# A change to a kernel

A Trainium2 kernel in Tile. Each change is traced through the code before it is run; then its result is given, and at the end why.

## The inputs

From the reference program:

~~~python
kernel_name = 'mk_conv_seq_d2_conv_nchw512_56f4fe'
~~~

The reference program's inputs, by name, type and shape:

~~~text
x: float32 [4, 512, 64, 64]
L0_conv_wq: float32 [512, 512]
L0_conv_wk: float32 [512, 512]
L0_conv_wv: float32 [512, 512]
L0_conv_dw_kernel: float32 [1536, 1, 5, 5]
L0_conv_pw_kernel: float32 [1536, 8, 1, 1]
L0_conv_proj_kernel: float32 [512, 1024, 1, 1]
L0_conv_bn_gamma: float32 [512]
L0_conv_bn_beta: float32 [512]
L0_conv_bn_mean: float32 [512]
L0_conv_bn_var: float32 [512]
L1_conv_w_branch: float32 [4, 128, 512]
L1_conv_b_branch: float32 [4, 128]
L1_conv_bn_gamma: float32 [4, 128]
L1_conv_bn_beta: float32 [4, 128]
L1_conv_w_att1: float32 [64, 512]
L1_conv_b_att1: float32 [64]
L1_conv_w_att2: float32 [512, 64]
L1_conv_b_att2: float32 [512]
L1_conv_w_fuse: float32 [512, 512]
L1_conv_b_fuse: float32 [512]
L1_conv_ln_gamma: float32 [512]
L1_conv_ln_beta: float32 [512]
~~~

## The kernel

This version passes the check below. Parts that the changes do not touch are left out, as marked.

~~~python
from contextlib import ExitStack
import concourse.bass as bass
import concourse.tile as tile
from concourse import mybir
from concourse.bass import ts
from concourse._compat import with_exitstack
F32 = mybir.dt.float32
AF = mybir.ActivationFunctionType
ALU = mybir.AluOpType
AX = mybir.AxisListType
B, C, H, W = 4, 512, 64, 64
N = H * W
P = 128
NCH = C // P
NG = 4
NJ = N // 512
WB = W + 2
KEY, VALUE, QUERY = range(3)
(V_BNG, V_BNB, V_BNM, V_BNV, V_BRB, V_BRG, V_BRBETA, V_ATT2, V_LNG, V_LNB, V_FB) = range(11)
NV = 11
ATT_EPS = 1e-15
BN0_EPS = 1e-5
BN1_SCALE = 1.0 / (1.0 + 1e-5) ** 0.5
SOBEL_EPS = 1e-8
LN_EPS = 1e-6
HB, WH = H // 2, W // 2
STRIPS = [(half, k) for half in range(2) for k in range(4)]
KV_ORDER = (1, 0, 2, 3, 4, 5, 6, 7)
Q_ORDER = (6, 7, 5, 4, 3, 2, 1, 0)
OUT_STRIPS = [(half, u, row) for half in range(2) for u in range(2) for row in range(2)]
BLOCKS = [(dx, dy) for dx in (0, -1, 1) for dy in (0, -1, 1)]
VROW = (W + 4) * 66
PATCH = 4 * 8 * 66
CONST = {}
_at = 0
for _name, _n in (("ident", P), ("bdmask", P), ("hmask", 32), ("spread", P), ("csum", P), ("jmask", 4), ("esel", 8)):
    CONST[_name] = slice(_at, _at + _n)
    _at += _n
NCONST = _at
SHARE_Y, SHARE_E, SHARE_F = 90.0, 450.0, 100.0
WAIT_Y, WAIT_E, WAIT_F = 32.0, 16.0, 26.0
FILL_Y, FILL_F = 6.9, 2.95
FILL_FIRST, FILL_ATT = 34.0, 18.0
ALONE = 10
FILL_EACH = ((NCH * NJ - ALONE) * FILL_Y + 40 * FILL_F - FILL_FIRST - FILL_ATT) / (4 * NJ // 2 - 1)
LEFT_E = 14.0
T_PROJ, T_TURN, T_SCORES, T_CONV, T_CORR, T_SMALL = 3.4, 0.5, 0.3, 9.6, 1.0, 0.9
WORK, VALS = 18, 3
def _span(d, n):
    return max(0, -d), n - max(0, d)
@with_exitstack
def conv_seq_kernel(
    ctx: ExitStack, tc, x, wqkv, dpk, wtab, proj, projc, pwk, bn0, consts, vec, watt1, batt1, watt2, wbr, wfuse, out
):
    nc = tc.nc
    const = ctx.enter_context(tc.tile_pool(name="const", bufs=1))
    small = ctx.enter_context(tc.tile_pool(name="small", bufs=2))
    psum = ctx.enter_context(tc.tile_pool(name="psum", bufs=4, space=bass.MemoryType.PSUM))
    dram = ctx.enter_context(tc.tile_pool(name="dram", bufs=2, space=bass.MemoryType.DRAM))
    front = ctx.enter_context(ExitStack())
    keep = front.enter_context(tc.tile_pool(name="keep", bufs=1))
    xst = front.enter_context(tc.tile_pool(name="xst", bufs=5))
    mini = front.enter_context(tc.tile_pool(name="mini", bufs=2))
    gw = front.enter_context(tc.tile_pool(name="gw", bufs=2))
    vals = front.enter_context(tc.tile_pool(name="vals", bufs=VALS))
    work = front.enter_context(tc.tile_pool(name="work", bufs=WORK))
    ctx.enter_context(tc.manual_schedule(engines={mybir.EngineType.PE}))
    def work_tile(name, n=512):
        return work.tile([P, 512], F32, tag="w", name=name)[:, :n]
    def ps_tile(name):
        return psum.tile([P, 512], F32, tag="ps", name=name)
    def quad_tiles(name):
        return [psum.tile([P, 512], F32, tag="quad", name=name) for _ in range(4)]
    def squares(ap):
        return ap.rearrange("p (b r x c) -> p r c x b", b=8, r=2, c=2)
    def every(ap, c):
        return ap.rearrange("p (n c) -> p c n", c=4)[:, c, :]
    def rows(ap, width=W):
        return ap.rearrange("p (r c) -> p r c", c=width)
    consts_sb = const.tile([P, NCONST], F32, name="consts_sb")
    table = {name: consts_sb[:, at] for name, at in CONST.items()}
    ident, bdmask, hmask, spread = table["ident"], table["bdmask"], table["hmask"], table["spread"]
    vec_sb = const.tile([P, NV, 4], F32, name="vec_sb")
    batt1_sb = const.tile([64, 1], F32, name="batt1_sb")
    def const_col(name, value):
        t = const.tile([P, 1], F32, name=name)
        nc.gpsimd.memset(t, value)
        return t
# ... lines 89 to 92 left out
    ones = const.tile([P, P], F32, name="ones")
    nc.gpsimd.memset(ones, 1.0)
    inps = {}
    for t in (KEY, QUERY):
        inps[t] = keep.tile([P, 4, HB + 2, WH], F32, name=f"inp{t}")
# ... lines 98 to 100 left out
    for n in range(3):
        vt = keep.tile([P, 4, 4, 33], F32, name=f"vt{n}")
        nc.gpsimd.memset(vt, 1.0)
        vts.append(vt)
    near = [dram.tile([2, H + 4, W + 4, 66], F32, name=f"near{n}", bufs=1) for n in range(2)]
    mixed = dram.tile([NG, P, C], F32, name="mixed", bufs=1)
    def near_border(v):
        zeros = vals.tile([P, PATCH], F32, name="zeros", tag="vals")
        nc.gpsimd.memset(zeros, 0.0)
        for at in (0, W + 2):
            for half in (v[0], v[1]):
                nc.sync.dma_start(
                    out=half[:, at : at + 2, :].rearrange("r x d -> r (x d)"), in_=zeros[0 : H + 4, 0:132]
                )
                nc.sync.dma_start(
                    out=half[at : at + 2, :, :].rearrange("r x d -> x r d"),
                    in_=zeros[0 : W + 4, 0:132].rearrange("p (r d) -> p r d", r=2),
                )
    inv0 = const.tile([P, 4], F32, name="inv0")
    shift0 = const.tile([P, 4], F32, name="shift0")
    inv0_row = const.tile([P, C], F32, name="inv0_row")
    scale1 = const.tile([P, 4], F32, name="scale1")
    shift1 = const.tile([P, 4], F32, name="shift1")
    fbias = const.tile([P, 4], F32, name="fbias")
# ... lines 125 to 142 left out
    def center_bias():
        fb_ps = ps_tile("fb_ps")
        nc.tensor.matmul(fb_ps[:, 0:4], lhsT=ones, rhs=vec_sb[:, V_FB, :], start=True, stop=True)
        fb_mean = const.tile([P, 1], F32, name="fb_mean")
        nc.vector.tensor_reduce(fb_mean, fb_ps[:, 0:4], AX.X, ALU.add)
        nc.vector.tensor_scalar(fb_mean, fb_mean, 1.0 / C, None, ALU.mult)
        nc.vector.tensor_scalar(fbias, vec_sb[:, V_FB, :], fb_mean, None, ALU.subtract)
    ys = [dram.tile([4, P, WB, WB], F32, name=f"y{n}", bufs=1) for n in range(2)]
    zero_row = const.tile([P, NCH, WB], F32, name="zero_row")
    nc.gpsimd.memset(zero_row, 0.0)
    def border(y):
        for r in (0, H + 1):
            nc.sync.dma_start(out=y[:, :, r, :].rearrange("c p w -> p c w"), in_=zero_row)
    xs = {}
    first = ExitStack()
    x_first = first.enter_context(tc.tile_pool(name="x_first", bufs=12, side="right"))
    class Group:
        def __init__(self, b, heads, cheads, folded, g):
            self.b, self.heads, self.cheads, self.folded, self.g = b, heads, cheads, folded, g
            self.near_dram = near[(NG * b + g) % 2]
            self.w, self.mat = {}, {}
            self.strip, self.rq, self.held, self.conv, self.near = {}, {}, {}, {}, {}
            self.nears = iter([(half, jp, b) for half in range(2) for jp in range(2) for b in range(2)])
        def load_w(self, t):
            self.w[t] = gw.tile([P, NCH, P], F32, name="w_sb", tag="w_sb", bufs=3)
            nc.sync.dma_start(out=self.w[t], in_=wqkv[self.g, t])
        def load_mat(self, t):
            dp = gw.tile([P, 4, 44], F32, name="dp_sb", tag="dp_sb", bufs=2)
            nc.sync.dma_start(out=dp, in_=dpk[self.g, t // QUERY])
            self.mat[t] = gw.tile([P, 4, 36, 8], F32, name="mat", tag="mat")
            nc.gpsimd.tensor_tensor(
                self.mat[t],
                dp[:, :, 0:36].unsqueeze(3).to_broadcast([P, 4, 36, 8]),
                dp[:, :, 36:44].unsqueeze(2).to_broadcast([P, 4, 36, 8]),
                ALU.mult,
            )
        def load_x(self, j):
            xs[self.b, j] = []
            for n in range(2):
                pool = x_first if self.b == 0 and j not in Q_ORDER[:2] else xst
                xt = pool.tile([P, 2, 512], F32, name="xt", tag="xt")
                nc.sync.dma_start(out=xt, in_=x[self.b, j, :, 2 * n : 2 * n + 2, :])
                xs[self.b, j] += [xt[:, 0, :], xt[:, 1, :]]
# ... lines 186 to 189 left out
            ps = ps_tile("proj")
# ... lines 191 to 196 left out
            s = work_tile("strip")
            nc.scalar.copy(s, ps)
            if t == QUERY:
                self.rq[j] = work_tile("rq")
# ... lines 201 to 207 left out
        def values(self, j):
            half, k = STRIPS[j]
            ps = ps_tile("val")
            for c in range(4):
                for n in range(NCH):
                    nc.tensor.matmul(
                        ps[:, ts(c, P)], lhsT=every(xs[self.b, j][n], c), rhs=self.w[VALUE][:, n, :],
                        start=(n == 0), stop=(n == NCH - 1),
                    )
            if self.b and j not in Q_ORDER[:2]:
                del xs[self.b, j]
            vt = vts[KV_ORDER.index(j) % 3]
            nc.vector.tensor_copy(
                vt.rearrange("p c q d -> p (c q) d")[:, :, 0:32], ps.rearrange("p (a d) -> p a d", d=32)
            )
            row, col = divmod(k, 2)
            for jp in range(2):
                nc.sync.dma_start(
                    out=self.near_dram[
                        jp, 2 + row + 32 * half : 2 + row + 32 * half + 32 : 2, 2 + col : 2 + col + W : 2, :
                    ].rearrange("r (x c) d -> r x c d", c=4),
                    in_=vt[:, :, 2 * jp : 2 * jp + 2, :].rearrange("p c q d -> p c (q d)"),
                )
        def turn(self, j):
            kt_ps = ps_tile("tr")
            for c in range(4):
                nc.tensor.transpose(kt_ps[:, ts(c, P)], every(self.strip[j], c), ident)
            kt = work_tile("kt")
            nc.scalar.activation(kt, kt_ps, AF.Relu)
            self.held[j] = kt, vts[KV_ORDER.index(j) % 3]
            del self.strip[j]
        def scores(self, j):
# ... lines 240 to 247 left out
            if j == KV_ORDER[0]:
                self.s = mini.tile([P, 33], F32, name="s_sb")
# ... lines 250 to 252 left out
            if j == KV_ORDER[-1]:
                self.ks = mini.tile([P, 32], F32, name="ks_sb")
                nc.vector.tensor_scalar(self.ks, hmask, self.s[:, 32:33], None, ALU.mult)
                self.sb = mini.tile([P, 4, 32], F32, name="sbd", bufs=1)
# ... lines 257 to 260 left out
        def fold_turn(self):
            t_ps = ps_tile("st")
            nc.tensor.transpose(t_ps[:, 0:P], self.sb.rearrange("p q d -> p (q d)"), ident)
            self.st = mini.tile([P, P], F32, name="stt", bufs=1)
            nc.scalar.copy(self.st, t_ps[:, 0:P])
            self.p = work_tile("p")
            nc.sync.dma_start(out=self.p, in_=proj[self.g])
        def fold(self):
            ps = ps_tile("fold")
            nc.tensor.matmul(ps, lhsT=self.st, rhs=self.p, start=True, stop=True)
            f = work_tile("f")
            nc.vector.tensor_mul(f, ps, inv0_row)
            nc.sync.dma_start(out=self.folded[0, :, self.g, :], in_=f)
        def invert(self, den):
            rec = work_tile("rec")
            nc.vector.tensor_scalar(rec, den, ATT_EPS, None, ALU.add)
            nc.vector.reciprocal(rec, rec)
            return rec
        def denominators(self, half):
            den = ps_tile("den")
            for k in range(4):
                nc.tensor.matmul(
                    den[32 * k : 32 * k + 32, :], lhsT=self.ks, rhs=self.rq[4 * half + k], start=True, stop=True
                )
            self.rec = self.invert(den)
        def spread_out(self, rec):
            banks = quad_tiles("over")
            for k in range(4):
                q = slice(32 * k, 32 * k + 32)
                nc.tensor.matmul(banks[k], lhsT=spread[q, :], rhs=rec[q, :], start=True, stop=True)
            return banks
        def divide(self, half):
            banks = self.spread_out(self.rec)
            for k in range(4):
                q = work_tile("q")
                nc.vector.tensor_mul(q, self.rq.pop(4 * half + k), banks[k])
                row, col = divmod(k, 2)
                nc.sync.dma_start(
                    out=self.heads[half, :, row, :, self.g, col, :].rearrange("u p x -> p u x"),
                    in_=q.rearrange("p (u x) -> p u x", u=2),
                )
        def convolve(self, t, half):
            banks = quad_tiles("cv")
            for n, (dx, dy) in enumerate(BLOCKS):
                c0, c1 = _span(dx, WH)
                at = 4 * (3 * (dx + 1) + dy + 1)
                r0 = 1 + 16 * half + dy
                for j in range(4):
                    for i in range(4):
                        q = slice(32 * i, 32 * i + 32)
                        nc.tensor.matmul(
                            rows(banks[i], WH)[32 * j : 32 * j + 32, :, c0:c1],
                            lhsT=self.mat[t][q, j, at : at + 4, :],
                            rhs=inps[t][q, j, r0 : r0 + 16, c0 + dx : c1 + dx],
                            start=(n == 0), stop=(n == len(BLOCKS) - 1),
                        )
            outs = []
            for i in range(4):
                o = work_tile("co")
                if t == KEY:
                    if half == 0 and i == 0:
                        self.ksum = mini.tile([P, 4, 4], F32, name="ksum")
                    for r in range(2):
                        nc.scalar.activation(
                            o.rearrange("p (r c x b) -> p r c x b", r=2, c=2, b=8)[:, r], squares(banks[i])[:, r],
                            AF.Relu, accum_out=self.ksum[:, 2 * half + r, i : i + 1],
                        )
                else:
                    nc.scalar.activation(o, banks[i], AF.Relu)
                outs.append(o)
            self.conv[t] = outs
        def conv_turn(self, half, i):
            kt_ps = ps_tile("ctr")
            for c in range(4):
                nc.tensor.transpose(kt_ps[:, ts(c, P)], self.conv[KEY][i][:, ts(c, P)], ident)
            kt = work_tile("ckt")
            nc.scalar.copy(kt, kt_ps)
            self.held["c", i] = kt
        def load_near(self, count):
            for _ in range(count):
                half, jp, b = at = next(self.nears, (None,) * 3)
                if half is not None:
                    self.near[at] = vals.tile([P, PATCH], F32, name="near", tag="vals")
                    for part in range(2):
                        v = self.near_dram[jp, 4 * (8 * half + b), 32 * part]
                        nc.sync.dma_start(
                            out=self.near[at][64 * part : 64 * part + 64, :],
                            in_=bass.AP(v.tensor, v.offset, [[4 * 66, 8], [VROW, 32], [1, 8 * 66]]),
                        )
        def correlate(self, half, jp, step):
            if step == 0:
                self.banks = [psum.tile([P, 512], F32, tag="quad", name="corr") for _ in range(2)]
            b, r = step // 2, step % 2
            v = self.near[half, jp, b].rearrange("p (r x d) -> p r x d", r=4, x=8)
            r0, r1 = (2 * r, 4) if b == 0 else (0, 2 + 2 * r)
            w0 = 4 * b + r0 - 2 * r
            for n in (2 * r, 2 * r + 1):
                c0 = 2 * (n % 2)
                for jj in range(2):
                    for i in range(4):
                        at = P * n + 32 * (2 * jp + jj)
                        nc.tensor.matmul(
                            self.banks[jj][32 * i : 32 * i + 32, 48 * w0 : 48 * (w0 + r1 - r0)],
                            lhsT=self.held["c", i][:, at : at + 32],
                            rhs=v[:, r0:r1, c0 : c0 + 6, 33 * jj + 8 * i : 33 * jj + 8 * i + 8],
                            start=(b == 0 and n == 0), stop=(b == 1 and n == 3),
                        )
            if step == 3:
                self.weigh(half, jp)
            if step % 2:
                del self.near[half, jp, b]
                self.load_near(1)
        def weigh(self, half, jp):
            if half == 0 and jp == 0:
                self.ct = mini.tile([P, 2, 4, 8], F32, name="ct", bufs=1)
            for n in range(2):
                w = work_tile("weighed", 288)
                nc.vector.tensor_mul(w, self.banks[n][:, 0:288], self.wtab[:, 2 * jp + n, :])
                nc.vector.tensor_reduce(
                    self.ct[:, half, 2 * jp + n, :], w.rearrange("p (a d) -> p d a", d=8), AX.X, ALU.add
                )
        def load_wtab(self):
            self.wtab = gw.tile([P, 4, 288], F32, name="wtab_sb", tag="wtab_sb", bufs=1)
            nc.sync.dma_start(out=self.wtab, in_=wtab[self.g])
        def load_pc(self):
            self.pc = work_tile("pc")
            if self.b:
                nc.sync.dma_start(out=self.pc, in_=mixed[self.g])
            else:
                self.rest = work_tile("projc")
                nc.sync.dma_start(out=self.rest, in_=projc[self.g])
                self.pw = mini.tile([P, 8], F32, name="pw")
                nc.sync.dma_start(out=self.pw, in_=pwk[self.g])
        def mix(self):
            if self.b:
                return
            pwb = mini.tile([P, 16, 8], F32, name="pwb", bufs=1)
            nc.vector.tensor_mul(
                pwb, bdmask.rearrange("p (h d) -> p h d", d=8), self.pw.unsqueeze(1).to_broadcast([P, 16, 8])
            )
            ps = ps_tile("mix")
            nc.tensor.matmul(ps, lhsT=pwb.rearrange("p h d -> p (h d)"), rhs=self.rest, start=True, stop=True)
            nc.scalar.copy(self.pc, ps)
            nc.sync.dma_start(out=mixed[self.g], in_=self.pc)
        def conv_sums(self):
            total = mini.tile([P, 4], F32, name="ktotal")
            nc.vector.tensor_reduce(total, self.ksum.rearrange("p a i -> p i a"), AX.X, ALU.add)
            ps = ps_tile("ksum_ps")
            nc.tensor.matmul(ps[:, 0:4], lhsT=table["csum"], rhs=total, start=True, stop=True)
            self.kc = mini.tile([P, 4, 32], F32, name="kc_sb", bufs=1)
            for i in range(4):
                nc.vector.tensor_scalar(self.kc[:, i, :], hmask, ps[:, i : i + 1], None, ALU.mult)
        def conv_weights(self):
            st = mini.tile([P, 4, 8], F32, name="cst", bufs=1)
            nc.vector.tensor_add(st, self.ct[:, 0], self.ct[:, 1])
            self.cst = mini.tile([P, 4, 4, 8], F32, name="cstw", bufs=1)
            nc.vector.tensor_mul(
                self.cst, st.unsqueeze(1).to_broadcast([P, 4, 4, 8]),
                table["jmask"].unsqueeze(2).unsqueeze(3).to_broadcast([P, 4, 4, 8]),
            )
        def conv_heads(self):
            ps = ps_tile("heads_ps")
            nc.tensor.matmul(
                ps[:, 0:8], lhsT=self.cst.rearrange("p i j d -> p (i j d)"), rhs=table["esel"], start=True, stop=True
            )
            self.csb = mini.tile([P, 16, 8], F32, name="csb", bufs=1)
            nc.vector.tensor_mul(
                self.csb, bdmask.rearrange("p (h e) -> p h e", e=8), ps[:, 0:8].unsqueeze(1).to_broadcast([P, 16, 8])
            )
        def conv_fold(self):
            ps = ps_tile("cfold")
            nc.tensor.matmul(ps, lhsT=self.csb.rearrange("p h e -> p (h e)"), rhs=self.pc, start=True, stop=True)
            self.pc = None
            f = work_tile("f")
            nc.vector.tensor_mul(f, ps, inv0_row)
            nc.sync.dma_start(out=self.folded[1, :, self.g, :], in_=f)
        def conv_denominators(self, half):
            den = ps_tile("cden")
            for i in range(4):
                nc.tensor.matmul(
                    den[32 * i : 32 * i + 32, :], lhsT=self.kc[:, i, :], rhs=self.conv[QUERY][i], start=True, stop=True
                )
            self.crec = self.invert(den)
        def conv_divide(self, half):
            banks = self.spread_out(self.crec)
            for i in range(4):
                q = work_tile("cq")
                nc.vector.tensor_mul(q, self.conv[QUERY][i], banks[i])
                nc.sync.dma_start(out=self.cheads[half, self.g, i], in_=q)
        def keys_and_values(self, before):
            def pj(t, j):
                return [(T_PROJ, lambda: self.project(KEY, KV_ORDER[j]) if t == KEY else self.values(KV_ORDER[j]))]
            def tr(j):
                return [(T_TURN, lambda: self.turn(KV_ORDER[j]))]
            def sc(j):
                return [(T_SCORES, lambda: self.scores(KV_ORDER[j]))]
            def q(method, *args):
                t = {"convolve": T_CONV, "correlate": T_CORR, "load_pc": 0.0}.get(method, T_SMALL)
                return [(t, lambda: getattr(before, method)(*args))] if before else []
            def co(jp, first):
                return q("correlate", 1, jp, first) + q("correlate", 1, jp, first + 1)
            return sum([
                pj(KEY, 0), q("conv_sums"), pj(VALUE, 0), q("divide", 0), pj(KEY, 1), pj(VALUE, 1), co(0, 0), tr(0),
                pj(KEY, 2), co(0, 2), pj(VALUE, 2), sc(0), tr(1), co(1, 0), pj(KEY, 3), co(1, 2), q("load_pc"), pj(VALUE, 3), sc(1), tr(2),
                q("convolve", QUERY, 0), pj(KEY, 4), q("mix"), q("conv_weights"), sc(2), tr(3), pj(VALUE, 4),
                q("conv_heads"), q("conv_denominators", 0), pj(KEY, 5), q("conv_fold"), q("conv_divide", 0), sc(3), tr(4),
# ... lines 467 to 470 left out
        def queries(self):
            def pj(j):
                return [(T_PROJ, lambda: self.project(QUERY, Q_ORDER[j]))]
            def cv(half):
                return [(T_CONV, lambda: self.convolve(KEY, half))]
            def ct(half, i):
                return [(T_TURN, lambda: self.conv_turn(half, i))]
            def co(jp, first):
                return [(T_CORR, lambda c=c: self.correlate(0, jp, c)) for c in (first, first + 1)]
            def own(method, *args):
                return [(T_SMALL, lambda: getattr(self, method)(*args))]
            return sum([
                pj(0), own("scores", KV_ORDER[6]), own("turn", KV_ORDER[7]), pj(1), cv(0), pj(2), own("scores", KV_ORDER[7]), ct(0, 0), ct(0, 1), pj(3),
                ct(0, 2), own("denominators", 1), ct(0, 3), own("fold_turn"), pj(4), own("divide", 1), pj(5), co(0, 0),
# ... lines 485 to 487 left out
    def project_out(b, heads, cheads, folded, side):
# ... lines 489 to 491 left out
        with ExitStack() as stack:
            pool = stack.enter_context(tc.tile_pool(name=f"Y{b}", bufs=1, side=side, reuse_waits="tile"))
            fold_sb = []
            for n in range(2):
                t = pool.tile([P, NG, C], F32, name=f"fold_sb{n}")
# ... lines 497 to 499 left out
            for n in range(2):
                t = pool.tile([P, 8, WB], F32, name=f"yt{n}")
# ... lines 502 to 504 left out
            def load(half, u, row):
                hd = []
                for g in range(2 * NG):
                    t = pool.tile([P, 512], F32, name="hd", tag="hd", bufs=11 if side == "right" else 10)
                    if g < NG:
                        nc.sync.dma_start(out=t, in_=heads[half, u, row, :, g].rearrange("p c x -> p (c x)"))
                    else:
                        for col in range(2):
                            nc.sync.dma_start(
                                out=t[:, ts(col, 256)],
                                in_=cheads[half, g - NG].rearrange("i (j m e) x -> m (i j) e x", j=4, m=4)[
                                    2 * row + col, :, :, ts(u, 256)
                                ],
                            )
                    hd.append(t)
                return hd
            def image(ap):
                return ap.rearrange("p (c r x) -> p r x c", c=2, r=8)
            for n, (half, u, row) in enumerate(OUT_STRIPS):
                hd = load(half, u, row)
                if n == 0:
                    yield WAIT_Y
                for c in range(NCH):
                    xr = pool.tile([P, 512], F32, name="xr", tag="xr", bufs=3)
                    j = 4 * half + 2 * row
                    nc.sync.dma_start(
                        out=xr.rearrange("p (c x) -> p c x", c=2),
                        in_=x[b, j : j + 2, :, c, 256 * u : 256 * u + 256].rearrange("c p x -> p c x"),
                    )
                    ps = ps_tile("yps")
                    for g in range(2 * NG):
# ... lines 536 to 538 left out
                        )
                    yt = yts[c % 2]
                    nc.vector.scalar_tensor_tensor(
                        yt[:, :, 1 : W + 1].rearrange("p r (x c) -> p r x c", c=2), image(ps),
                        shift0[:, c : c + 1], image(xr), ALU.add, ALU.add,
                    )
                    at = 1 + row + 16 * (2 * half + u)
                    nc.sync.dma_start(out=y[c, :, at : at + 15 : 2, :], in_=yt)
                    yield SHARE_Y / (NJ * NCH)
    def edge_branches(b, efs, pool_sb, side):
        y = ys[b % 2]
        with ExitStack() as stack:
            pool = stack.enter_context(tc.tile_pool(name=f"E{b}", bufs=2, side=side, reuse_waits="tile"))
            wbr_sb = pool.tile([P, 4, NCH, P], F32, name="wbr_sb", bufs=1)
# ... lines 553 to 559 left out
            def edges(u, pair):
                win = pool.tile([P, 2, (tall + 2) * WB], F32, name="win", tag="win")
# ... lines 562 to 568 left out
                maps = pool.tile([P, 4, 2, tall * WB], F32, name="maps", tag="maps", bufs=3)
                flat = maps.rearrange("p k c x -> p (k c x)")
                lap, sobel, grad = (maps[:, n, :, 0:run] for n in (0, 2, 3))
                dv = pool.tile([P, 2, 2, tall * WB], F32, name="dv", tag="dv", bufs=1)
# ... lines 573 to 579 left out
                nc.vector.tensor_add(lap, mid[:, :, 0:run], mid[:, :, 2 : run + 2])
                nc.vector.scalar_tensor_tensor(lap, mid[:, :, 1 : run + 1], -6.0, lap, ALU.mult, ALU.add)
                nc.vector.tensor_add(lap, lap, smooth[:, :, 1 : run + 1])
                lap2 = pool.tile([P, 2, run], F32, name="lap2", tag="lap2", bufs=1)
                nc.scalar.activation(lap2, lap, AF.Square)
                first, second = (
                    maps[:, n : n + 2].rearrange("p k c x -> p (k c) x")[:, :, 0:run] for n in (0, 2)
                )
# ... lines 588 to 596 left out
            def product(ps, k, c, maps):
                nc.tensor.matmul(
                    rows(ps), lhsT=wbr_sb[:, k, c, :], rhs=rows(maps[:, slot[k], c % 2, :], WB)[:, :, 0:W],
                    start=(c == 0), stop=(c == NCH - 1),
                )
            def store(u, ks, parts):
                o = pool.tile([P, 2, wide], F32, name="ef_o", tag="ef_o")
                for n, k in enumerate(ks):
                    nc.scalar.activation(
                        o[:, n, :], parts[n], AF.Gelu,
                        bias=shift1[:, k : k + 1], scale=scale1[:, k : k + 1], accum_out=pool_sb[:, k, u : u + 1],
                    )
                at, step = wide * u % 512, ks[1] - ks[0]
                nc.scalar.dma_start(out=efs[wide * u // 512][:, ks[0] : ks[1] + 1 : step, at : at + wide], in_=o)
            def branches(u, ks, maps):
                bank = ps_tile("br")
                parts = [bank[:, 0:wide], bank[:, wide : 2 * wide]]
                for n, k in enumerate(ks):
                    for c in range(NCH):
                        product(parts[n], k, c, maps[c // 2])
                store(u, ks, parts)
# ... lines 618 to 647 left out
    def fuse_out(b, efs, pool_sb, side):
        y = ys[b % 2]
        with ExitStack() as stack:
            pool = stack.enter_context(tc.tile_pool(name=f"F{b}", bufs=2, side=side, reuse_waits="tile"))
            wf_sb = pool.tile([P, NCH, C], F32, name="wf_sb", bufs=1)
            nc.sync.dma_start(out=wf_sb, in_=wfuse)
            watt1_sb = pool.tile([P, NCH, 64], F32, name="watt1_sb", tag="sq", bufs=3)
            nc.sync.dma_start(out=watt1_sb, in_=watt1)
            watt2_sb = pool.tile([64, C], F32, name="watt2_sb", tag="sq", bufs=3)
            nc.sync.dma_start(out=watt2_sb, in_=watt2)
            wf_mean = small.tile([P, NCH], F32, name="wf_mean")
            nc.vector.tensor_reduce(wf_mean, wf_sb, AX.X, ALU.add)
            nc.vector.tensor_scalar(wf_mean, wf_mean, 1.0 / C, None, ALU.mult)
            yield 0.0
            pooled = small.tile([P, 4], F32, name="pooled")
# ... lines 663 to 671 left out
            hid = small.tile([64, 1], F32, name="hid")
# ... lines 673 to 677 left out
            att = small.tile([P, 4], F32, name="att")
# ... lines 679 to 684 left out
            yield 8.0
            share = SHARE_F / (NJ * 5)
            late = b >= B - 2
            pieces = [(j, 0, 512) for j in range(NJ)]
            if b == B - 1:
                pieces[-1:] = [(NJ - 1, 0, 256), (NJ - 1, 256, 512)]
            def fuse(c, ef, zs, total, n):
                ps = ps_tile("zps")[:, :n]
                for k in range(4):
                    nc.tensor.matmul(ps, lhsT=wf_sb[:, k, ts(c, P)], rhs=ef[k], start=(k == 0), stop=(k == 3))
                sq = total if c == 0 else pool.tile([P, 512], F32, name="sq", tag="sq", bufs=3)[:, :n]
                nc.scalar.activation(sq, ps, AF.Square, bias=fbias[:, c : c + 1])
                z = pool.tile([P, 512], F32, name="z", tag="z", bufs=8 if late else 6)[:, :n]
                if b == B - 2:
# ... lines 699 to 704 left out
            def norm(piece, zs, total):
# ... lines 706 to 709 left out
                rstd = pool.tile([P, 512], F32, name="rstd", tag="rstd", bufs=1)[:, :n]
# ... lines 711 to 713 left out
                for c in range(NCH):
                    z = zs[c]
                    yr = pool.tile([P, 8 * WB], F32, name="yr", tag="yr")[:, : high * WB]
# ... lines 717 to 726 left out
            for piece in pieces + [None]:
                if piece:
                    j, first, end = piece
                    n = end - first
                    ef = []
                    for k in range(4):
                        t = pool.tile([P, 512], F32, name="ef", tag="ef", bufs=8)[:, :n]
                        nc.sync.dma_start(out=t, in_=efs[j][:, k, first:end])
                        ef.append(t)
                    zs = []
                    total = pool.tile([P, 512], F32, name="total", tag="total")[:, :n]
# ... lines 738 to 754 left out
    def stages(b, heads, cheads, folded, side="right"):
        efs = [dram.tile([P, 4, 512], F32, name=f"ef{j}") for j in range(NJ)]
        pool_sb = small.tile([P, 4, 2 * NJ if side == "right" else NJ], F32, name="pool_sb")
        return [
            project_out(b, heads, cheads, folded, side), edge_branches(b, efs, pool_sb, side),
            fuse_out(b, efs, pool_sb, side),
        ]
    groups = []
    for b in range(B):
        heads = dram.tile([2, 2, 2, P, NG, 2, 256], F32, name="heads")
        cheads = dram.tile([2, NG, 4, P, 512], F32, name="cheads")
        folded = dram.tile([2, P, NG, C], F32, name="folded")
        groups += [Group(b, heads, cheads, folded, g) for g in range(NG)]
    behind, due = [], [0.0]
    def advance(share):
        due[0] += share
        while behind and due[0] > 0:
            step = next(behind[0], None)
            if step is None:
                behind.pop(0)
            else:
                due[0] -= step
        if not behind:
            due[0] = 0.0
    def run(steps):
        for t, step in steps:
            step()
            advance(t * pace)
# ... lines 783 to 811 left out
    for method, args in (
        ("load_pc", ()), ("conv_sums", ()), *(("correlate", (1, 0, c)) for c in range(4)), ("divide", (0,)),
        *(("correlate", (1, 1, c)) for c in range(4)), ("convolve", (QUERY, 0)), ("mix", ()), ("conv_weights", ()),
        ("conv_denominators", (0,)), ("conv_heads", ()), ("conv_fold", ()), ("conv_divide", (0,)),
        ("convolve", (QUERY, 1)), ("conv_denominators", (1,)), ("conv_divide", (1,)),
# ... lines 817 to 832 left out
    def fill(much):
        nonlocal spent, given
        given += much
        while rest and spent < given:
            spent += FILL_Y if rest[0] is projected else FILL_F
            if next(rest[0], None) is None:
                if rest.pop(0) is projected:
                    next(fused)
# ... lines 841 to 846 left out
    for _ in range(3):
# ... lines 848 to 850 left out
        for _ in stage:
            pass
def kernel(**inputs):
# ... lines 854 to 858 left out
    wqkv = np.concatenate([a["L0_conv_wq"], a["L0_conv_wk"], a["L0_conv_wv"]], axis=0)
    wqkv = wqkv[order]
    wqkv = wqkv.reshape(NG, 3, P, NCH, P).transpose(0, 1, 4, 3, 2)
    dw = a["L0_conv_dw_kernel"].reshape(3 * C, 5, 5)[order].reshape(NG, 3, 4, 4, 8, 5, 5)
    dwk = np.zeros((NG, 3, 4, 8, 2, 2, 4, 3, 3, 2, 2), dw.dtype)
    for at in np.ndindex(2, 2, 3, 3, 2, 2):
        row, col, dx, dy, m_row, m_col = at
# ... lines 866 to 870 left out
    pwk = pw.transpose(0, 1, 3, 5, 2, 4)[:, [KEY, QUERY]]
    pwk = np.broadcast_to(pwk[:, :, :, :, None], (NG, 2, 4, 8, 4, 4, 8))
    pwk = pwk.reshape(NG, 2, P, 4, 8)
    dpk = np.concatenate([dwk, pwk], axis=4)
    wtab = np.zeros((NG, 4, 2, 2, 8, 4, 6, 6, 8), dw.dtype)
# ... lines 876 to 879 left out
    wtab = wtab.reshape(NG, P, 4, 288)
    pwv = pw[:, VALUE].transpose(0, 2, 1, 3, 4).reshape(NG, P, 8)
    proj = a["L0_conv_proj_kernel"].reshape(C, 2 * NG, P).transpose(1, 2, 0)
    projc = proj[NG:].reshape(NG, 4, 4, 8, C).transpose(0, 2, 1, 3, 4).reshape(NG, P, C)
    bn0 = np.stack([a["L0_conv_bn_gamma"], a["L0_conv_bn_var"]])
    bn0 = np.broadcast_to(bn0[:, None], (2, P, C))
# ... lines 886 to 903 left out
    vec = np.stack([a[n].reshape(4, P) for n in names]).transpose(2, 0, 1)
    arrays = {
        "x": a["x"].reshape(B, NCH, P, 2, 16, 2, WH, 2).transpose(0, 3, 5, 7, 2, 1, 4, 6).reshape(B, NJ, P, NCH, 512),
        "wqkv": wqkv,
        "dpk": dpk,
        "wtab": wtab,
        "proj": proj[:NG],
        "projc": projc,
# ... lines 912 to 923 left out
    for name, v in arrays.items():
        v = np.ascontiguousarray(v)
        sent[f"in_{name}"] = v
        args.append(nc.dram_tensor(f"in_{name}", v.shape, mybir.dt.from_np(v.dtype), kind="ExternalInput").ap())
    args.append(nc.dram_tensor("out_0", (B, NCH, P, N), F32, kind="ExternalOutput").ap())
# ... lines 929 to 933 left out
~~~

## The check

Each version is built for the chip and then run in the instruction-level simulator with its race detector on. The run must end, and the outputs must be finite and agree with the reference within bounds. A version can fail by a data race, a semaphore race, a deadlock, NaN or inf, wrong values, a read of memory that it has not written, or a refusal by the build. The simulator fills memory that was never written with NaN and refuses most reads of bytes that still belong to an earlier tile. Tile gives a tile its slot at its first write; tiles of one tag take their slots in the order in which the code first writes them, while other ready work may be reordered; a deadlock over slots is found when the kernel is built.

## Change 1, to the kernel above

~~~diff
--- before.py
+++ after.py
@@ -29,8 +29,8 @@
 Q_ORDER = (6, 7, 5, 4, 3, 2, 1, 0)
 OUT_STRIPS = [(half, u, row) for half in range(2) for u in range(2) for row in range(2)]
 BLOCKS = [(dx, dy) for dx in (0, -1, 1) for dy in (0, -1, 1)]
-VROW = (W + 4) * 66
-PATCH = 4 * 8 * 66
+PIX = 4 * 33
+PATCH = 4 * 8 * PIX
 CONST = {}
 _at = 0
 for _name, _n in (("ident", P), ("bdmask", P), ("hmask", 32), ("spread", P), ("csum", P), ("jmask", 4), ("esel", 8)):
@@ -45,12 +45,12 @@
 FILL_EACH = ((NCH * NJ - ALONE) * FILL_Y + 40 * FILL_F - FILL_FIRST - FILL_ATT) / (4 * NJ // 2 - 1)
 LEFT_E = 14.0
 T_PROJ, T_TURN, T_SCORES, T_CONV, T_CORR, T_SMALL = 3.4, 0.5, 0.3, 9.6, 1.0, 0.9
-WORK, VALS = 18, 3
+WORK, VALS = 17, 2
 def _span(d, n):
     return max(0, -d), n - max(0, d)
 @with_exitstack
 def conv_seq_kernel(
-    ctx: ExitStack, tc, x, wqkv, dpk, wtab, proj, projc, pwk, bn0, consts, vec, watt1, batt1, watt2, wbr, wfuse, out
+    ctx: ExitStack, tc, x, xrow, wqkv, dpk, wtab, proj, projc, pwk, bn0, consts, vec, watt1, batt1, watt2, wbr, wfuse, out
 ):
     nc = tc.nc
     const = ctx.enter_context(tc.tile_pool(name="const", bufs=1))
@@ -73,8 +73,6 @@
         return [psum.tile([P, 512], F32, tag="quad", name=name) for _ in range(4)]
     def squares(ap):
         return ap.rearrange("p (b r x c) -> p r c x b", b=8, r=2, c=2)
-    def every(ap, c):
-        return ap.rearrange("p (n c) -> p c n", c=4)[:, c, :]
     def rows(ap, width=W):
         return ap.rearrange("p (r c) -> p r c", c=width)
     consts_sb = const.tile([P, NCONST], F32, name="consts_sb")
@@ -102,19 +100,15 @@
         vt = keep.tile([P, 4, 4, 33], F32, name=f"vt{n}")
         nc.gpsimd.memset(vt, 1.0)
         vts.append(vt)
-    near = [dram.tile([2, H + 4, W + 4, 66], F32, name=f"near{n}", bufs=1) for n in range(2)]
+    near = [dram.tile([H + 4, W + 4, PIX], F32, name=f"near{n}", bufs=1) for n in range(2)]
     mixed = dram.tile([NG, P, C], F32, name="mixed", bufs=1)
     def near_border(v):
         zeros = vals.tile([P, PATCH], F32, name="zeros", tag="vals")
         nc.gpsimd.memset(zeros, 0.0)
         for at in (0, W + 2):
-            for half in (v[0], v[1]):
+            for ap in (v[:, at : at + 2, :], v[at : at + 2, :, :].rearrange("r x d -> x r d")):
                 nc.sync.dma_start(
-                    out=half[:, at : at + 2, :].rearrange("r x d -> r (x d)"), in_=zeros[0 : H + 4, 0:132]
-                )
-                nc.sync.dma_start(
-                    out=half[at : at + 2, :, :].rearrange("r x d -> x r d"),
-                    in_=zeros[0 : W + 4, 0:132].rearrange("p (r d) -> p r d", r=2),
+                    out=ap, in_=zeros[0 : H + 4, 0 : 2 * PIX].rearrange("p (n d) -> p n d", n=2)
                 )
     inv0 = const.tile([P, 4], F32, name="inv0")
     shift0 = const.tile([P, 4], F32, name="shift0")
@@ -161,8 +155,8 @@
             self.b, self.heads, self.cheads, self.folded, self.g = b, heads, cheads, folded, g
             self.near_dram = near[(NG * b + g) % 2]
             self.w, self.mat = {}, {}
-            self.strip, self.rq, self.held, self.conv, self.near = {}, {}, {}, {}, {}
-            self.nears = iter([(half, jp, b) for half in range(2) for jp in range(2) for b in range(2)])
+            self.strip, self.rq, self.held, self.conv, self.near, self.banks = {}, {}, {}, {}, {}, {}
+            self.nears = iter([(half, b) for half in range(2) for b in range(2)])
         def load_w(self, t):
             self.w[t] = gw.tile([P, NCH, P], F32, name="w_sb", tag="w_sb", bufs=3)
             nc.sync.dma_start(out=self.w[t], in_=wqkv[self.g, t])
@@ -211,7 +205,7 @@
             for c in range(4):
                 for n in range(NCH):
                     nc.tensor.matmul(
-                        ps[:, ts(c, P)], lhsT=every(xs[self.b, j][n], c), rhs=self.w[VALUE][:, n, :],
+                        ps[:, ts(c, P)], lhsT=xs[self.b, j][n][:, ts(c, P)], rhs=self.w[VALUE][:, n, :],
                         start=(n == 0), stop=(n == NCH - 1),
                     )
             if self.b and j not in Q_ORDER[:2]:
@@ -221,17 +215,16 @@
                 vt.rearrange("p c q d -> p (c q) d")[:, :, 0:32], ps.rearrange("p (a d) -> p a d", d=32)
             )
             row, col = divmod(k, 2)
-            for jp in range(2):
+            for y in range(4):
+                at = 2 + row + 2 * y + 32 * half
                 nc.sync.dma_start(
-                    out=self.near_dram[
-                        jp, 2 + row + 32 * half : 2 + row + 32 * half + 32 : 2, 2 + col : 2 + col + W : 2, :
-                    ].rearrange("r (x c) d -> r x c d", c=4),
-                    in_=vt[:, :, 2 * jp : 2 * jp + 2, :].rearrange("p c q d -> p c (q d)"),
+                    out=self.near_dram[at : at + 25 : 8, 2 + col : 2 + col + W : 2, :].rearrange("c x d -> x c d"),
+                    in_=vt[32 * y : 32 * y + 32].rearrange("p c q d -> p c (q d)"),
                 )
         def turn(self, j):
             kt_ps = ps_tile("tr")
             for c in range(4):
-                nc.tensor.transpose(kt_ps[:, ts(c, P)], every(self.strip[j], c), ident)
+                nc.tensor.transpose(kt_ps[:, ts(c, P)], self.strip[j][:, ts(c, P)], ident)
             kt = work_tile("kt")
             nc.scalar.activation(kt, kt_ps, AF.Relu)
             self.held[j] = kt, vts[KV_ORDER.index(j) % 3]
@@ -338,20 +331,20 @@
             self.held["c", i] = kt
         def load_near(self, count):
             for _ in range(count):
-                half, jp, b = at = next(self.nears, (None,) * 3)
+                half, b = at = next(self.nears, (None,) * 2)
                 if half is not None:
                     self.near[at] = vals.tile([P, PATCH], F32, name="near", tag="vals")
                     for part in range(2):
-                        v = self.near_dram[jp, 4 * (8 * half + b), 32 * part]
+                        v = self.near_dram[4 * (8 * half + b), 32 * part]
                         nc.sync.dma_start(
                             out=self.near[at][64 * part : 64 * part + 64, :],
-                            in_=bass.AP(v.tensor, v.offset, [[4 * 66, 8], [VROW, 32], [1, 8 * 66]]),
+                            in_=bass.AP(v.tensor, v.offset, [[4 * PIX, 8], [(W + 4) * PIX, 32], [1, 8 * PIX]]),
                         )
-        def correlate(self, half, jp, step):
-            if step == 0:
-                self.banks = [psum.tile([P, 512], F32, tag="quad", name="corr") for _ in range(2)]
-            b, r = step // 2, step % 2
-            v = self.near[half, jp, b].rearrange("p (r x d) -> p r x d", r=4, x=8)
+        def correlate(self, half, b, step):
+            jp, r = divmod(step, 2)
+            if b == 0 and r == 0:
+                self.banks[jp] = [psum.tile([P, 512], F32, tag="quad", name="corr") for _ in range(2)]
+            v = self.near[half, b].rearrange("p (r x d) -> p r x d", r=4, x=8)
             r0, r1 = (2 * r, 4) if b == 0 else (0, 2 + 2 * r)
             w0 = 4 * b + r0 - 2 * r
             for n in (2 * r, 2 * r + 1):
@@ -360,22 +353,22 @@
                     for i in range(4):
                         at = P * n + 32 * (2 * jp + jj)
                         nc.tensor.matmul(
-                            self.banks[jj][32 * i : 32 * i + 32, 48 * w0 : 48 * (w0 + r1 - r0)],
+                            self.banks[jp][jj][32 * i : 32 * i + 32, 48 * w0 : 48 * (w0 + r1 - r0)],
                             lhsT=self.held["c", i][:, at : at + 32],
-                            rhs=v[:, r0:r1, c0 : c0 + 6, 33 * jj + 8 * i : 33 * jj + 8 * i + 8],
+                            rhs=v[:, r0:r1, c0 : c0 + 6, 33 * (2 * jp + jj) + 8 * i : 33 * (2 * jp + jj) + 8 * i + 8],
                             start=(b == 0 and n == 0), stop=(b == 1 and n == 3),
                         )
+            if b == 1 and r == 1:
+                self.weigh(half, jp)
             if step == 3:
-                self.weigh(half, jp)
-            if step % 2:
-                del self.near[half, jp, b]
+                del self.near[half, b]
                 self.load_near(1)
         def weigh(self, half, jp):
             if half == 0 and jp == 0:
                 self.ct = mini.tile([P, 2, 4, 8], F32, name="ct", bufs=1)
             for n in range(2):
                 w = work_tile("weighed", 288)
-                nc.vector.tensor_mul(w, self.banks[n][:, 0:288], self.wtab[:, 2 * jp + n, :])
+                nc.vector.tensor_mul(w, self.banks[jp][n][:, 0:288], self.wtab[:, 2 * jp + n, :])
                 nc.vector.tensor_reduce(
                     self.ct[:, half, 2 * jp + n, :], w.rearrange("p (a d) -> p d a", d=8), AX.X, ALU.add
                 )
@@ -457,8 +450,8 @@
             def q(method, *args):
                 t = {"convolve": T_CONV, "correlate": T_CORR, "load_pc": 0.0}.get(method, T_SMALL)
                 return [(t, lambda: getattr(before, method)(*args))] if before else []
-            def co(jp, first):
-                return q("correlate", 1, jp, first) + q("correlate", 1, jp, first + 1)
+            def co(b, first):
+                return q("correlate", 1, b, first) + q("correlate", 1, b, first + 1)
             return sum([
                 pj(KEY, 0), q("conv_sums"), pj(VALUE, 0), q("divide", 0), pj(KEY, 1), pj(VALUE, 1), co(0, 0), tr(0),
                 pj(KEY, 2), co(0, 2), pj(VALUE, 2), sc(0), tr(1), co(1, 0), pj(KEY, 3), co(1, 2), q("load_pc"), pj(VALUE, 3), sc(1), tr(2),
@@ -475,8 +468,8 @@
                 return [(T_CONV, lambda: self.convolve(KEY, half))]
             def ct(half, i):
                 return [(T_TURN, lambda: self.conv_turn(half, i))]
-            def co(jp, first):
-                return [(T_CORR, lambda c=c: self.correlate(0, jp, c)) for c in (first, first + 1)]
+            def co(b, first):
+                return [(T_CORR, lambda c=c: self.correlate(0, b, c)) for c in (first, first + 1)]
             def own(method, *args):
                 return [(T_SMALL, lambda: getattr(self, method)(*args))]
             return sum([
@@ -518,19 +511,13 @@
                             )
                     hd.append(t)
                 return hd
-            def image(ap):
-                return ap.rearrange("p (c r x) -> p r x c", c=2, r=8)
             for n, (half, u, row) in enumerate(OUT_STRIPS):
                 hd = load(half, u, row)
                 if n == 0:
                     yield WAIT_Y
                 for c in range(NCH):
                     xr = pool.tile([P, 512], F32, name="xr", tag="xr", bufs=3)
-                    j = 4 * half + 2 * row
-                    nc.sync.dma_start(
-                        out=xr.rearrange("p (c x) -> p c x", c=2),
-                        in_=x[b, j : j + 2, :, c, 256 * u : 256 * u + 256].rearrange("c p x -> p c x"),
-                    )
+                    nc.sync.dma_start(out=xr, in_=xrow[b, n, :, c, :])
                     ps = ps_tile("yps")
                     for g in range(2 * NG):
                         nc.tensor.matmul(
@@ -539,8 +526,9 @@
                         )
                     yt = yts[c % 2]
                     nc.vector.scalar_tensor_tensor(
-                        yt[:, :, 1 : W + 1].rearrange("p r (x c) -> p r x c", c=2), image(ps),
-                        shift0[:, c : c + 1], image(xr), ALU.add, ALU.add,
+                        yt[:, :, 1 : W + 1].rearrange("p r (x c) -> p r x c", c=2),
+                        ps.rearrange("p (c r x) -> p r x c", c=2, r=8), shift0[:, c : c + 1],
+                        xr.rearrange("p (r x c) -> p r x c", c=2, r=8), ALU.add, ALU.add,
                     )
                     at = 1 + row + 16 * (2 * half + u)
                     nc.sync.dma_start(out=y[c, :, at : at + 15 : 2, :], in_=yt)
@@ -580,7 +568,7 @@
                 nc.vector.tensor_add(lap, mid[:, :, 0:run], mid[:, :, 2 : run + 2])
                 nc.vector.scalar_tensor_tensor(lap, mid[:, :, 1 : run + 1], -6.0, lap, ALU.mult, ALU.add)
                 nc.vector.tensor_add(lap, lap, smooth[:, :, 1 : run + 1])
-                lap2 = pool.tile([P, 2, run], F32, name="lap2", tag="lap2", bufs=1)
+                lap2 = win[:, :, 0:run]
                 nc.scalar.activation(lap2, lap, AF.Square)
                 first, second = (
                     maps[:, n : n + 2].rearrange("p k c x -> p (k c) x")[:, :, 0:run] for n in (0, 2)
@@ -649,11 +637,12 @@
         y = ys[b % 2]
         with ExitStack() as stack:
             pool = stack.enter_context(tc.tile_pool(name=f"F{b}", bufs=2, side=side, reuse_waits="tile"))
+            late = b >= B - 2
             wf_sb = pool.tile([P, NCH, C], F32, name="wf_sb", bufs=1)
             nc.sync.dma_start(out=wf_sb, in_=wfuse)
-            watt1_sb = pool.tile([P, NCH, 64], F32, name="watt1_sb", tag="sq", bufs=3)
+            watt1_sb = pool.tile([P, NCH, 64], F32, name="watt1_sb", tag="sq", bufs=3 if late else 2)
             nc.sync.dma_start(out=watt1_sb, in_=watt1)
-            watt2_sb = pool.tile([64, C], F32, name="watt2_sb", tag="sq", bufs=3)
+            watt2_sb = pool.tile([64, C], F32, name="watt2_sb", tag="sq", bufs=3 if late else 2)
             nc.sync.dma_start(out=watt2_sb, in_=watt2)
             wf_mean = small.tile([P, NCH], F32, name="wf_mean")
             nc.vector.tensor_reduce(wf_mean, wf_sb, AX.X, ALU.add)
@@ -684,7 +673,6 @@
                 )
             yield 8.0
             share = SHARE_F / (NJ * 5)
-            late = b >= B - 2
             pieces = [(j, 0, 512) for j in range(NJ)]
             if b == B - 1:
                 pieces[-1:] = [(NJ - 1, 0, 256), (NJ - 1, 256, 512)]
@@ -692,7 +680,7 @@
                 ps = ps_tile("zps")[:, :n]
                 for k in range(4):
                     nc.tensor.matmul(ps, lhsT=wf_sb[:, k, ts(c, P)], rhs=ef[k], start=(k == 0), stop=(k == 3))
-                sq = total if c == 0 else pool.tile([P, 512], F32, name="sq", tag="sq", bufs=3)[:, :n]
+                sq = total if c == 0 else pool.tile([P, 512], F32, name="sq", tag="sq", bufs=3 if late else 2)[:, :n]
                 nc.scalar.activation(sq, ps, AF.Square, bias=fbias[:, c : c + 1])
                 z = pool.tile([P, 512], F32, name="z", tag="z", bufs=8 if late else 6)[:, :n]
                 if b == B - 2:
@@ -730,7 +718,7 @@
                     n = end - first
                     ef = []
                     for k in range(4):
-                        t = pool.tile([P, 512], F32, name="ef", tag="ef", bufs=8)[:, :n]
+                        t = pool.tile([P, 512], F32, name="ef", tag="ef", bufs=8 if late else 7)[:, :n]
                         nc.sync.dma_start(out=t, in_=efs[j][:, k, first:end])
                         ef.append(t)
                     zs = []
@@ -904,6 +892,7 @@
     vec = np.stack([a[n].reshape(4, P) for n in names]).transpose(2, 0, 1)
     arrays = {
         "x": a["x"].reshape(B, NCH, P, 2, 16, 2, WH, 2).transpose(0, 3, 5, 7, 2, 1, 4, 6).reshape(B, NJ, P, NCH, 512),
+        "xrow": a["x"].reshape(B, NCH, P, 4, 8, 2, W).transpose(0, 3, 5, 2, 1, 4, 6).reshape(B, NJ, P, NCH, 512),
         "wqkv": wqkv,
         "dpk": dpk,
         "wtab": wtab,
~~~

### Trace

1. Inventory, in diff order.
- Constants: `PIX` = 132, `PATCH` = 4224 floats, `VROW` gone, `WORK` 17, `VALS` 2.
- Signature gains `xrow`; `every` is removed.
- `near` becomes `[68, 68, 132]`; `near_border` writes two slabs per `at`.
- `Group` gets a `banks` dict; `nears` yields `(half, b)`.
- `values` and `turn` take contiguous 128-pixel slices; the store becomes four DMAs, over `y`.
- `load_near`, `correlate` and `weigh` use the new patch, with `banks[jp]` on tag `quad`.
- `co` helpers rename `jp` to `b`.
- `project_out` reads `xrow`.
- `edges`: `lap2` aliases `win`.
- `fuse_out`: fewer `sq` and `ef` buffers when not late.
- Host: adds the `xrow` array.

2. Does the pixel order agree in `values`? The host puts pixel (r, x), r in 0..15 and x in 0..31, at 32r + x. Slice c, partition p holds 128c + p, so r = 4c + p//32 and x = p%32. For y = p//32 the row in `near` is 2 + row + 32·half + 8c + 2y. The DMA takes `at : at + 25 : 8` with `at = 2 + row + 2 * y + 32 * half`, four rows, c = 0..3. Source `vt[32y:32y+32]` is [32, 4, 132], and the rearranged destination is [32, 4, 132]. For y = 0, row = 0, half = 0 the rows are 2, 10, 18, 26; the last case has at = 41 and rows 41, 49, 57, 65. All lie within 68. `turn` uses the same slices, so keys and values share a pixel order; the body of `scores` is left out.

3. Borders: `v[:, at : at + 2, :]` is [68, 2, 132], and `zeros[0:68, 0:264]` splits to the same shape. The other slab, transposed, is also [68, 2, 132]. Rows and columns 0, 1, 66, 67 are covered, and the strips cover 2..65, so no DRAM pixel stays unwritten.

4. `load_near`: the source has 8·32·1056 elements and the destination 64·4224, both 270336. The last row is 4·(8+1)+31 = 67 and the last column is 32+28+7 = 67, both in bounds. In `correlate`, the slice start 33·(2·jp+jj)+8i is at most 99+24 = 123, ending at 131, inside 132. It skips the ones column of each q.

5. `xrow`: the reshape gives (b, n, p, 4, 8, 2, W), transposed to (b, 4, row, p, n, 8, W). Index `n` of `OUT_STRIPS` is 4·half + 2·u + row, which equals 2·(2·half+u) + row. The row inside is 16·(2·half+u) + 2r + row, matching `at = 1 + row + 16 * (2 * half + u)`. The view `p (r x c) -> p r x c` is [P, 8, 32, 2], like the output. The call site that passes `xrow` is partly left out.

6. `lap2 = win[:, :, 0:run]` overwrites the window. Tile orders it after the printed reads of `mid`; whether a later line reads `win` lies in the part left out.

7. Space: front gains 2·16896 − 3·8448 = 8448 bytes and loses one work slot of 2048, net +6400. Not-late F falls by 4096, from 53376 to 49280, which equals Y on the right: 16384 + 4224 + 22528 + 6144 = 49280. The complete total cannot be formed, since the lines of E and some constants are left out.

8. PSUM: tags `ps` and `quad` take 4 slots each, which is all eight banks. How many `quad` slots does `correlate` now hold? Before, one `jp` opened two tiles at step 0 and `weigh` read them at step 3, so two were held. Now the allocation runs at `b == 0 and r == 0`:
- correlate(half, 0, 0): jp 0, opens banks[0], two tiles.
- step 1: jp 0, r 1, adds to them.
- step 2: jp 1, r 0, opens banks[1], two more.
- step 3: jp 1, r 1. Four tiles are open.
- correlate(half, 1, 1) runs `weigh` for jp 0, and (half, 1, 3) for jp 1.
From (0, 2) to (1, 1) every `quad` slot belongs to an unfinished sum.

9. Is anything using `quad` scheduled between b = 0 and b = 1? In `keys_and_values`, `q("divide", 0)` comes before `co(0, 0)`. From `co(0, 0)` to `co(1, 2)` the printed steps are `tr`, `pj`, `sc`; `tr` and `pj` on their printed lines take `ps` tiles, and the body of `scores` is left out. `q("convolve", QUERY, 0)` follows `co(1, 2)`. That stretch likely closes. The tail of `queries` is left out.

10. The list for the last group is printed and unchanged: `load_pc`, `conv_sums`, `*(("correlate", (1, 0, c)) for c in range(4))`, then `("divide", (0,))`, then `*(("correlate", (1, 1, c)) for c in range(4))`. The middle argument used to be `jp`, so jp 0 was finished and weighed before `divide`. It is now `b`. After the first four calls, all four slots hold `corr` tiles.

11. `divide(0)` calls `spread_out`, whose `quad_tiles("over")` makes four more `quad` tiles, and its first matmul writes `banks[0]`. That write needs the slot of the first `corr` tile, whose last accesses are the matmuls of correlate(1, 1, 0..1) and the multiply in `weigh(1, 0)`. Those matmuls are issued after `divide`.

12. Could the tensor engine run the later matmuls first? `tc.manual_schedule(engines={mybir.EngineType.PE})` keeps PE in written order, and the Trainium skill's TensorE page says matmuls start and complete in program order, only weight loads being pulled ahead. So `over` waits for a release that sits behind `over` on the same queue. The cycle is fixed, with no dependence on timing.

13. `vals`: two slots, and each patch is dropped at its step 3 before `load_near(1)`. The initial count is in a line left out, so nothing is concluded there.

14. Weighing: the pixel layout, patch bounds and `xrow` order hold. The `lap2` alias and the space total stay open on unseen lines. The certain fault is the slot cycle on `quad` in the last group's list: four partial sums held, four more tiles wanted in front of their completion. The forecast is a deadlock over slots, found when the kernel is built.

Verdict before the run: it deadlocks (chance of passing: 4 in 100).

### Result

The version deadlocked.

~~~text
DeadlockException: Deadlock detected!
Tile over_34002 (needed by I-34006, InstMatmult from kernel.py::283) is waiting for a slot of tag 'quad' of pool 'psum' (bufs=4); all of that tag's slots are held by corr_33902, corr_33903, corr_33949, corr_33950.
Tile maps_34301 (needed by I-34307, InstTensorTensor from kernel.py::568) is waiting for a slot of tag 'maps' (without tag= or offset=, a tile's tag is its name) of pool 'E2' (bufs=3); all of that tag's slots are held by maps_33847, maps_33969, maps_34024.
Tile win_34404 (needed by I-34405, InstDMACopy from kernel.py::550) is waiting for a slot of tag 'win' (without tag= or offset=, a tile's tag is its name) of pool 'E2' (bufs=2); all of that tag's slots are held by win_34299, win_34318.
Tile dv_34321 (needed by I-34322, InstTensorTensor from kernel.py::563) is waiting for a slot of tag 'dv' (without tag= or offset=, a tile's tag is its name) of pool 'E2' (bufs=1); all of that tag's slots are held by dv_34302.
If the tiles on a line above must be live at the same time, raise bufs= for their tag or give some of them another tag.
  line 918, in kernel: with tile.TileContext(nc) as tc:
~~~

## Trying a fix

Steps 10 to 12 found it: `over_34002`, needed by I-34006 in `spread_out`, waits while four `corr` tiles hold tag `quad` (bufs=4). `divide` can run outside the open sums; moving it before them copies `keys_and_values`. The waits in `E2` likely follow from this stall.

~~~diff
--- before.py
+++ after.py
@@ -799,5 +799,5 @@
     last = groups[-1]
     for method, args in (
-        ("load_pc", ()), ("conv_sums", ()), *(("correlate", (1, 0, c)) for c in range(4)), ("divide", (0,)),
+        ("load_pc", ()), ("conv_sums", ()), ("divide", (0,)), *(("correlate", (1, 0, c)) for c in range(4)),
         *(("correlate", (1, 1, c)) for c in range(4)), ("convolve", (QUERY, 0)), ("mix", ()), ("conv_weights", ()),
         ("conv_denominators", (0,)), ("conv_heads", ()), ("conv_fold", ()), ("conv_divide", (0,)),
~~~

No `quad` request remains between the b = 0 and b = 1 calls in the last list. Nothing printed there before `divide` creates `self.rec` or `rq`, so both exist at its new place. Four `q` tiles now come earlier among 17 work slots, but each needs only its multiply and store. The deadlock may have hidden a fault in the `lap2` alias over `win` or the smaller `sq` and `ef` counts; success is still likelier. Chance of passing: 84 in 100.

The patched version passed the check.

The run confirms that no slot cycle on `quad` is left; the patched version was not run on a chip. The patch cures the fault and adds no wait beyond the new place of `divide`. It gives up only having those matmuls between the two sets of `correlate` calls, and no part of the change. No other printed list needs the move. The `lap2` alias and the smaller pools passed only together with the rest.

## Why change 1 failed

A tile that waits for a slot must not stand, on an engine kept in written order, in front of instructions that the release of that slot depends on. The rule comes from the message, from the code's `manual_schedule` on PE and from how Tile hands out slots.

Before the change the middle argument of `correlate` was `jp`. The first four calls opened two tiles and weighed them, so `divide` could have its slots in turn.

On a chip. The build stops while the instructions are being ordered, so no program exists and nothing reaches a chip.

The trace in hindsight. Steps 8, 10 and 11 decide the case, and they hold: four open sums, an unchanged call list whose argument changed meaning, and four more tiles wanted in between. Step 12 rests on what `manual_schedule` is taken to do, and both runs agree with it.

Recounted, the front gains 8448 bytes less 2048, which is 6400. The not-late F pool and the right-hand Y pool both come to 49280. The greatest patch row and column are both 67.

Steps 6, 7, 9 and 13 left doubts on unprinted lines: the `lap2` alias, the space total, the tail of `queries` and the two `vals` slots. The patched version keeps all of these and passes, which settles them for this check.

To carry over. When a change reorders a loop so that more accumulators stay open between calls, count the slots of their tag at every call site, including lists that the diff leaves untouched. Look for another user of the tag written between the opening and the closing call on an engine kept in written order.
